# Per-bank handling of score and head products in PSUM, one shared bank allocator, and a re-spread, re-tuned schedule of the QKV and output-projection side work

A Trainium2 kernel in raw Bass, reviewed for correctness before it was run.

## The reference

~~~python
import numpy as np
import jax
import jax.numpy as jnp
def _softmax(x, axis=-1):
    return jax.nn.softmax(x, axis=axis)
def _gelu(x):
    return jax.nn.gelu(x, approximate=True)
def _silu(x):
    return jax.nn.silu(x)
def _sigmoid(x):
    return jax.nn.sigmoid(x)
def _layernorm(x, axis=-1, eps=1e-05):
    m = jnp.mean(x, axis=axis, keepdims=True)
    v = jnp.var(x, axis=axis, keepdims=True)
    return (x - m) / jnp.sqrt(v + eps)
def _scatter_add(tgt, idx, src, axis=0):
    return tgt.at[idx].add(src)
def _segment_sum(src, seg, n):
    return jax.ops.segment_sum(src, seg, n)
kernel_name = 'mk_macaron_d1_jaxref_r8_d4f7f5'
def setup_inputs(seed: int=0):
    np.random.seed(seed)
    _w = jnp.asarray
    def _L0_attn_setup():
        import jax, jax.numpy as jnp
        import numpy as np
        import math
        N_HEADS = 16
        def _rope_cache(seq_len, head_dim, dtype):
            half = head_dim // 2
            inv_freq = 1.0 / 10000.0 ** (jnp.arange(half, dtype=jnp.float32) / half)
            t = jnp.arange(seq_len, dtype=jnp.float32)
            freqs = jnp.einsum('t,f->tf', t, inv_freq)
            cos = jnp.repeat(jnp.cos(freqs), 2, axis=-1).astype(dtype)
            sin = jnp.repeat(jnp.sin(freqs), 2, axis=-1).astype(dtype)
            return (cos, sin)
        def _rotate_half(x):
            x1 = x[..., ::2]
            x2 = x[..., 1::2]
            return jnp.stack((-x2, x1), axis=-1).reshape(x.shape)
        key = jax.random.key(seed)
        ks = jax.random.split(key, 5)
        B, T, D = (2, 256, 256)
        s = 1.0 / math.sqrt(D)
        return {'x': jax.random.normal(ks[0], (B, T, D), dtype=jnp.float32), 'Wq': jax.random.normal(ks[1], (D, D), dtype=jnp.float32) * s, 'Wk': jax.random.normal(ks[2], (D, D), dtype=jnp.float32) * s, 'Wv': jax.random.normal(ks[3], (D, D), dtype=jnp.float32) * s, 'Wo': jax.random.normal(ks[4], (D, D), dtype=jnp.float32) * s}
    _L0_attn_in = _L0_attn_setup()
    def _L0_ffn_setup():
        import jax, jax.numpy as jnp
        import numpy as np
        HIDDEN = 256
        INTER = 704
        B, S = (2, 256)
        def _ternary(key, shape):
            return jax.random.randint(key, shape, -1, 2).astype(jnp.float32)
        key = jax.random.key(seed)
        ks = jax.random.split(key, 7)
        x = jax.random.normal(ks[0], (B, S, HIDDEN), dtype=jnp.float32)
        gate_w = _ternary(ks[1], (INTER, HIDDEN))
        up_w = _ternary(ks[2], (INTER, HIDDEN))
        down_w = _ternary(ks[3], (HIDDEN, INTER))
        gate_s = jax.random.uniform(ks[4], (INTER,), minval=0.01, maxval=0.1, dtype=jnp.float32)
        up_s = jax.random.uniform(ks[5], (INTER,), minval=0.01, maxval=0.1, dtype=jnp.float32)
        down_s = jax.random.uniform(ks[6], (HIDDEN,), minval=0.01, maxval=0.1, dtype=jnp.float32)
        return {'x': x, 'gate_w': gate_w, 'up_w': up_w, 'down_w': down_w, 'gate_s': gate_s, 'up_s': up_s, 'down_s': down_s}
    _L0_ffn_in = _L0_ffn_setup()
    _d = {'L0_attn_x': _L0_attn_in['x'], 'L0_attn_Wq': _L0_attn_in['Wq'], 'L0_attn_Wk': _L0_attn_in['Wk'], 'L0_attn_Wv': _L0_attn_in['Wv'], 'L0_attn_Wo': _L0_attn_in['Wo'], 'L0_ffn_gate_w': _L0_ffn_in['gate_w'], 'L0_ffn_up_w': _L0_ffn_in['up_w'], 'L0_ffn_down_w': _L0_ffn_in['down_w'], 'L0_ffn_gate_s': _L0_ffn_in['gate_s'], 'L0_ffn_up_s': _L0_ffn_in['up_s'], 'L0_ffn_down_s': _L0_ffn_in['down_s']}
    _x0 = _d['L0_attn_x']
    _d['L0_attn_x'] = jax.random.normal(jax.random.fold_in(jax.random.key(seed), 1), (4, 1024, 256), dtype=_x0.dtype)
    del _x0
    return _d
def reference(L0_attn_x, L0_attn_Wq, L0_attn_Wk, L0_attn_Wv, L0_attn_Wo, L0_ffn_gate_w, L0_ffn_up_w, L0_ffn_down_w, L0_ffn_gate_s, L0_ffn_up_s, L0_ffn_down_s):
    def _L0_attn_ref(x, Wq, Wk, Wv, Wo):
        import jax, jax.numpy as jnp
        import numpy as np
        import math
        N_HEADS = 16
        def _rope_cache(seq_len, head_dim, dtype):
            half = head_dim // 2
            inv_freq = 1.0 / 10000.0 ** (jnp.arange(half, dtype=jnp.float32) / half)
            t = jnp.arange(seq_len, dtype=jnp.float32)
            freqs = jnp.einsum('t,f->tf', t, inv_freq)
            cos = jnp.repeat(jnp.cos(freqs), 2, axis=-1).astype(dtype)
            sin = jnp.repeat(jnp.sin(freqs), 2, axis=-1).astype(dtype)
            return (cos, sin)
        def _rotate_half(x):
            x1 = x[..., ::2]
            x2 = x[..., 1::2]
            return jnp.stack((-x2, x1), axis=-1).reshape(x.shape)
        B, T, D = x.shape
        H = N_HEADS
        hd = D // H
        def proj(W):
            return (x @ W.T).reshape(B, T, H, hd).transpose(0, 2, 1, 3)
        q, k, v = (proj(Wq), proj(Wk), proj(Wv))
        cos, sin = _rope_cache(T, hd, x.dtype)
        q = q * cos + _rotate_half(q) * sin
        k = k * cos + _rotate_half(k) * sin
        att = jnp.einsum('bhqd,bhkd->bhqk', q, k) / math.sqrt(hd)
        mask = jnp.triu(jnp.full((T, T), -jnp.inf, dtype=att.dtype), k=1)
        att = jax.nn.softmax(att + mask, axis=-1)
        out = jnp.einsum('bhqk,bhkd->bhqd', att, v)
        out = out.transpose(0, 2, 1, 3).reshape(B, T, D)
        return out @ Wo.T
    def _L0_ffn_ref(x, gate_w, up_w, down_w, gate_s, up_s, down_s):
        import jax, jax.numpy as jnp
        import numpy as np
        HIDDEN = 256
        INTER = 704
        B, S = (2, 256)
        def _ternary(key, shape):
            return jax.random.randint(key, shape, -1, 2).astype(jnp.float32)
        b, s, h = x.shape
        xf = x.reshape(b * s, h)
        g = jnp.einsum('th,ih->ti', xf, gate_w) * gate_s
        u = jnp.einsum('th,ih->ti', xf, up_w) * up_s
        hdn = jax.nn.silu(g) * u
        out = jnp.einsum('ti,hi->th', hdn, down_w) * down_s
        return out.reshape(b, s, -1)
    x = L0_attn_x
    x = x + 0.5 * _L0_ffn_ref(_layernorm(x, axis=-1), L0_ffn_gate_w, L0_ffn_up_w, L0_ffn_down_w, L0_ffn_gate_s, L0_ffn_up_s, L0_ffn_down_s)
    x = x + _L0_attn_ref(_layernorm(x, axis=-1), L0_attn_Wq, L0_attn_Wk, L0_attn_Wv, L0_attn_Wo)
    x = x + 0.5 * _L0_ffn_ref(_layernorm(x, axis=-1), L0_ffn_gate_w, L0_ffn_up_w, L0_ffn_down_w, L0_ffn_gate_s, L0_ffn_up_s, L0_ffn_down_s)
    return x
_drawn_inputs = setup_inputs
def setup_inputs(seed=0):
    import zlib
    import numpy as np
    out = dict(_drawn_inputs(seed))
    spreads = {}
    factors = {}
    for name, (base, spread) in spreads.items():
        noise = np.random.default_rng([zlib.crc32(name.encode()), seed]).standard_normal(out[name].shape)
        drawn = base * np.exp(spread * noise) if base else spread * noise
        out[name] = jnp.asarray(drawn.astype(out[name].dtype))
    for name, factor in factors.items():
        out[name] = (out[name] * factor).astype(out[name].dtype)
    return out
~~~

## The kernel before

This version passed the check below.

Parts that the change does not touch are left out, as marked.

~~~python
from contextlib import ExitStack
import numpy as np
import concourse.bass as bass
from concourse import mybir
from concourse.alu_op_type import AluOpType as ALU
F32 = mybir.dt.float32
F32R = mybir.dt.float32r
BF16 = mybir.dt.bfloat16
ACT = mybir.ActivationFunctionType
AX = mybir.AxisListType.X
AXY = mybir.AxisListType.XY
P = 128
B, T, D = 4, 1024, 256
H, HD = 16, 16
INTER = 704
NT = B * T // P
BT = T // P
NI = 6
GUW = 2 * INTER
NG = 4
EPS = 1e-5
BIG = 1e30
WG_COLS = [(0, 384), (384, 768), (768, 1152), (1152, GUW)]
WD_ROWS = [(0, 3), (3, NI)]
def spread(steps, a, z):
    return [(a + (z - a) * (i + 0.5) / len(steps), s) for i, s in enumerate(steps)]
def qkv_steps(b, pr):
    out = [("a_stats", b, 0), ("a_norm", b, 0)] if pr == 0 else []
    out += [("a_turn", b, pr), ("qk", b, pr, 0), ("qk", b, pr, 1)]
# ... lines 30 to 32 left out
    return out + [("val", b, pr)]
def oproj_steps(b, pr):
    return [("o_turn", b, pr), ("proj", b, pr)]
def score_steps(gr, c2):
# ... lines 37 to 76 left out
    return 512 - max(j - 4 * c2, 0) * P
def side_steps(gr):
    b, g = divmod(gr, NG)
    plan = []
    if gr + 2 < 4 * NG:
        plan += [(STACK_AT, ("stack", gr + 2, 0)), (STACK_AT, ("stack", gr + 2, 1)), (STACK_AT, ("move", gr + 2))]
    side = []
    if b + 1 < B:
        for pr in ((0, 1), (2, 3), (), ())[g]:
            side += qkv_steps(b + 1, pr)
    if b:
        for pr in ((), (), (0, 1), (2, 3))[g - 2 if b == B - 1 else g]:
            side += oproj_steps(b - 1, pr)
    plan += spread(side, SIDE_FROM, SIDE_TO)
    if gr == 0:
        plan += [(0.0, ("move", 1)), (0.05, ("values_ones", 1)), (0.05, ("keys_ones", 1)), (STACK_AT, ("keys_ones", 2))]
    if gr == 4 * NG - 3:
        plan += [(0.6, ("load_gu", 2)), (0.6, ("load_down", 2))]
    if gr == 4 * NG - 2:
        plan += spread(ffn_weights(2), 0.0, 0.9)
# ... lines 97 to 99 left out
def early_steps():
    plan = [(FIRST_FROM, ("values_ones", 0)), (FIRST_FROM, ("keys_ones", 0))]
    plan += spread([s for pr in range(4) for s in qkv_steps(0, pr)], FIRST_FROM, FIRST_TO)
    plan += [(FIRST_TO, ("stack", 0, 0)), (FIRST_TO, ("stack", 0, 1)), (FIRST_TO, ("move", 0))]
    plan += [(SECOND_STACK, ("stack", 1, 0)), (SECOND_STACK, ("stack", 1, 1)), (SECOND_STACK, ("move_q", 1))]
    return sorted(plan, key=lambda x: x[0])
STACK_AT = 0.317
SIDE_FROM = 0
SIDE_TO = 0.818
SCORES_AHEAD = 0.039
HEAD_LATER = 0.349
SCORE_LATER = 0.334
HEAD_REST = 0
SCORE_REST = 0.73
SCORE_PULL = 4.4
SIDE_PULL = 9.86
WEIGH_LATER = 0.467
SAME_MODE = 0.112
SIDE_LATER = 0.272
TURN_LATER = 0.351
SIDE_EARLY = 0.152
SCORES_MOST = 0.03
FIRST_FROM = -6.22
FIRST_TO = -4.34
SECOND_STACK = -1.55
FIRST_SCORES_FROM = -1.61
FIRST_SCORES_TO = -0.617
FFN_PER_HEADS = 0.616
FFN_LATER = 0.267
NORM_EARLY = -0.462
FIRST_PULL = 0.617
PE_KINDS = ("head", "score", "weigh", "rows", "divide", "stack", "a_turn", "o_turn", "qk", "val", "proj", "gu", "xpose", "down")
class Schedule:
    def __init__(self):
        self.out = []
        self.pe = self.act = self.dve = self.pool = self.sp = 0.0
        self.mode = None
        self.free = [0.0] * 8
        self.bank = {}
        self.done = {}
        self.weighing = False
    def banks(self, n):
        if n == 2:
            return min([(0, 1), (2, 3), (4, 5)], key=lambda bs: max(self.free[b] for b in bs))
        return (min(range(7), key=lambda b: (self.free[b], b != 6)),)
    def two(self):
        return tuple(sorted(range(7 if self.weighing else 8), key=lambda b: (self.free[b], b < 6))[:2])
    def needs(self, kind, a):
        if kind == "head":
            return [("rows", a[0], a[1]), ("move", a[0])]
        if kind == "score":
            return [("move", a[0])]
        if kind == "weigh":
# ... lines 153 to 162 left out
            return [("a_norm" if kind == "a_turn" else "a_stats", *a)]
        if kind == "o_turn":
            return [("on", NG * a[0] + g, a[1] // 2) for g in range(NG)]
        if kind == "qk":
            return [("lh", *a[:2])] + ([("g", 4 * a[0] - 3)] if a[0] else [])
        if kind == "val":
            return [("lh", *a)]
        if kind == "proj":
            return [("olh", *a)]
        if kind in ("move", "move_q"):
            return [("g", a[0])]
        if kind == "ln_stats" and a[0] == 2:
            return [("xp", a[1] // 2, 2 * (a[1] % 2) + i) for i in range(2)]
# ... lines 176 to 186 left out
    def start(self, step):
# ... lines 188 to 193 left out
        else:
            ready = max([self.done[k] for k in self.needs(kind, a)] + [0.0])
        if kind == "weigh":
            if a[2] == 0:
                ready = max(ready, self.free[7])
        elif kind in ("gu", "down"):
            x, y = self.two()
            ready = max(ready, self.free[x], self.free[y] - (0.9 if kind == "gu" else 0.24))
        else:
            ready = max([ready] + [self.free[b] for b in self.banks(2 if kind in ("head", "score") else 1)])
        return max(self.pe + (0.09 if mode != self.mode else 0.0), ready + 0.03), mode
    def put(self, step):
        kind, a = step[0], step[1:]
# ... lines 207 to 212 left out
        if kind in ("head", "score"):
# ... lines 214 to 216 left out
            self.pe = t + 0.012 + 0.00042 * nn + (0.107 if new else 0.0)
            end = self.pe + 0.21
            if kind == "score" and a[1] // 4 == a[2]:
                self.pe += 0.1
                end += 0.1
            if kind == "head":
                self.act = max(self.act, end) + 0.052 + 0.00167 * n
                f = self.act + 0.12
                u = a[:3]
                if a[3] == 1:
                    if a[2] >= 4 * a[1]:
                        self.pool = max(self.pool, f + 0.04) + 0.64
                        f = self.pool
                    self.done["p", *u] = f + 0.04
                for b in bs:
                    self.free[b] = self.act + 0.15
            else:
                self.dve = max(self.dve, end) + 0.066 + 0.0021 * n
                for b in bs:
                    self.free[b] = self.dve + 0.12
        elif kind == "gu":
            gate, up = self.two()
            self.bank["gate", *a] = (gate,)
            self.pe = t + 0.91
            self.act = max(self.act, self.pe + 0.21) + 0.57
            self.free[gate] = self.act + 0.15
            if a[2] < 5:
                self.bank["up", *a] = (up,)
# ... lines 245 to 250 left out
                self.pool = max(self.pool, self.act + 0.15) + 1.3
                self.done["low", *a] = self.pool + 0.05
            else:
                self.dve = max(self.dve, self.act + 0.15) + 0.6
                self.done["low", *a] = self.dve + 0.12
        elif kind == "down":
            x, y = self.two()
            self.bank["down", *a, 0], self.bank["down", *a, 1] = (x,), (y,)
            self.pe = t + 5.2
            for pr, b in ((0, x), (1, y)):
                self.dve = max(self.dve, self.pe - 0.24 + 0.24 * pr + 0.21) + 0.6
                self.free[b] = self.dve + 0.12
                self.pool = max(self.pool, self.dve + 0.12) + 1.3
# ... lines 264 to 323 left out
def schedule(before):
# ... lines 325 to 343 left out
    scores = []
    for gr in range(4 * NG):
        for c2 in range(2):
            scores += [s for _, s in score_steps(gr, c2)] + [("shift", gr, c2)]
    sweight = sum(n for c2 in range(2) for n, _ in score_steps(1, c2))
    side = early_steps() + [(gr + x, s) for gr in range(4 * NG) for x, s in side_steps(gr)]
    urgent = []
    h = w = 0
    fh = -left
    f2 = 0.0
    fs = -1.0
    while True:
        while scores and scores[0][0] != "score":
# ... lines 357 to 436 left out
def psum_banks(order, chosen):
    rings = {"gu": [0, 1, 2, 3], "xpose": [4, 5]}
    at = dict.fromkeys(rings, -1)
    bank, before, held = {}, {}, {}
    def put(product, *bs):
        bank[product] = bs
        before[product] = list(dict.fromkeys(held[b] for b in bs if b in held))
        held.update(dict.fromkeys(bs, product))
    def take(ring, product):
        if product in chosen:
            put(product, *chosen[product])
# ... lines 448 to 450 left out
    for s in order:
        kind = s[0]
        if kind == "gu":
            take("gu", ("gate", *s[1:]))
            if s[3] < 5:
                take("gu", ("up", *s[1:]))
        elif kind == "down":
            for pr in range(2):
                put((*s, pr), *chosen[*s, pr])
        elif kind == "flag_all":
            put(s, 6)
        elif kind == "weigh":
            if s[3] == 0:
                put(("weigh", s[1], s[2]), 7)
        elif kind in PE_KINDS:
            take("xpose", s)
    return bank, before
SIGNALS = {
    "pe_xT": {"xpose": 1}, "act_xh": {"xpose": 1}, "dve_xl": {"xpose": 1},
    "dve_bn_f": {"ln_stats": 8}, "dve_var_f": {"ln_stats": 2}, "pool_rstd_f": {"ln_stats": 2}, "act_xn_f": {"ln_norm": 1},
    "act_silu": {"gu": 1}, "dve_h": {"gu": 1}, "act_hh": {"cast": 1},
    "dve_bn_a": {"a_stats": 4}, "dve_var_a": {"a_stats": 2}, "pool_rstd_a": {"a_stats": 2}, "act_xn_a": {"a_norm": 2},
    "pe_lT": {"a_turn": 1, "o_turn": 1}, "act_lh": {"a_turn": 1, "o_turn": 1}, "dve_ll": {"a_turn": 1, "o_turn": 1},
    "pe_proj": {"qk": 1, "val": 2, "proj": 2}, "dve_rope": {"qk": 2}, "pool_r": {"qk": 8}, "act_v": {"val": 1},
    "pe_zT": {"stack": 1}, "act_gh": {"stack": 1}, "dve_gl": {"stack": 1},
    "pe_s": {"score": 1}, "dve_max": {"score": 1}, "pe_nT": {"rows": 1}, "act_nt": {"rows": 4},
    "pe_st": {"head": 1}, "act_exp": {"head": 1}, "pe_pv": {"weigh": 1},
    "act_wh": {"split_gu": 1, "split_down": 1, "split_qkv": 1, "split_o": 1},
    "pool_wl": {"split_gu": 1, "split_down": 1, "split_qkv": 1, "split_o": 1},
    "pe_oT": {"divide": 1}, "dve_rc": {"divide": 1}, "dve_on": {"divide": 1}, "dve_xp": {"proj": 1},
    "pool_vone": {"values_ones": 1},
}
def counts(order):
# ... lines 484 to 486 left out
    n = dict.fromkeys(table, 0)
    def add(name, key, by=1):
        n[name] += by
        table[name][key] = n[name]
# ... lines 491 to 530 left out
def macaron(nc, x_in, wgu, wd, wqkv, wo, gsc, usc, dsc, ident_in, cos_in, sin_in, mask_in, out):
    ctx = ExitStack()
    with ctx:
# ... lines 534 to 548 left out
        def sem(name):
            if name not in sems:
                sems[name] = ctx.enter_context(nc.semaphore(name))
            return sems[name]
        def upto(name, *step):
            return sem(name), table[name][step]
        psum = ctx.enter_context(nc.psum_tensor("psum", [P, 8, 512], F32))
        X = place("X", [P, NT, D])
        IDT = place("IDT", [P, P])
        COS = place("COS", [P, BT, HD])
        SIN = place("SIN", [P, BT, HD])
        MASK = place("MASK", [P, 4, P], BF16)
        DS = place("DS", [P, D])
        GS = place("GS", [P, NI])
        US = place("US", [P, NI])
        NH = place("NH", [P, 4])
        ONE = place("ONE", [P, 1])
        FL = place("FL", [P, 16])
        FS = place("FS", [1, 1])
        FLAG = place("FLAG", [1, 2], mybir.dt.int32)
        WQH = place("WQH", [P, 2, 768], F32R)
        WQL = place("WQL", [P, 2, 768], F32R)
        WOH = place("WOH", [P, 2, D], F32R)
        WOL = place("WOL", [P, 2, D], F32R)
        raw = cursor[0]
        R = [place(f"R{i}", [P, BT, 2, 64]) for i in range(4)]
        V = [place("V0", [P, BT, 288])]
        raw_end = cursor[0]
        XNA = place("XNa", [P, 2, D])
        LH = place("LH", [P, 2, 2, P], F32R)
        LL = place("LL", [P, 2, 2, P], F32R)
# ... lines 580 to 585 left out
        Q = [place("Q0", [P, 2, T], F32R)]
        K = [place("K0", [P, 2, T], F32R)]
# ... lines 588 to 595 left out
        GH = place("GH", [P, T], F32R)
        GL = place("GL", [P, T], F32R)
        pt0 = cursor[0]
        PT = [place(f"PT{i}", [P, 4, 512]) for i in range(3)]
        on0 = cursor[0]
        ON = [place(f"ON{i}", [P, BT, D]) for i in range(2)]
        os0 = cursor[0]
        OS = place("OS", [P, 512])
        NMT = place("NMT", [16, 512], F32R)
        NP = [place(f"NP{i}", [P, 2, 8, 4]) for i in range(2)]
        NM = [place(f"NM{i}", [P, 2, 4, 32], F32R) for i in range(2)]
        RC = place("RC", [P, 16])
        SCORE_REST = place("STa", [P, 2, 6])
        MV = place("MVa", [P, 2, 2])
        VE = place("VEa", [P, 2])
        RS = place("RSa", [P, 2])
        NA = place("NAa", [P, 2])
        NB = place("NBa", [P, 2])
        STF = place("STf", [P, 4, 6])
        MVF = place("MVf", [P, 4, 2])
        VEF = place("VEf", [P, 4])
        RSF = place("RSf", [P, 4])
        NAF = place("NAf", [P, 4])
        NBF = place("NBf", [P, 4])
# ... lines 620 to 657 left out
        F = {ph: Ffn(ph) for ph in (1, 2)}
        MASKF = place("MASKF", [P, 4, P], at=rot)
        xsrc = x_in.rearrange("b (t p) d -> p (b t) d", p=P)
        xdst = out.rearrange("b (t p) d -> p (b t) d", p=P)
        def bank(*product):
            return psum[:, bank_of[product][0], :]
        def bank_pair(*product):
            a, b = bank_of[product]
            return psum[:, a:b + 1, :]
        def gu_range(i):
            return (slice(0, P), slice(0, P)) if i < 5 else (slice(0, 64), slice(64, P))
        def wait_bank(eng, *product):
            for old in bank_before[product]:
                kind = old[0]
                if kind == "xpose":
                    eng.wait_ge(*upto("dve_xl", *old))
                elif kind == "gate" and old[3] < 5:
                    eng.wait_ge(*upto("act_silu", "gu", *old[1:]))
                elif kind in ("gate", "up"):
                    eng.wait_ge(*upto("dve_h", "gu", *old[1:]))
                elif kind == "down":
                    eng.wait_ge(*upto("dve_t2", *old[1:]))
                elif kind == "flag_all":
                    eng.wait_ge(sem("dve_flag"), 8)
                elif kind in ("a_turn", "o_turn"):
                    eng.wait_ge(*upto("dve_ll", *old))
                elif kind == "qk":
                    eng.wait_ge(*upto("dve_rope", *old))
                elif kind == "val":
                    eng.wait_ge(*upto("act_v", *old))
                elif kind == "stack":
                    eng.wait_ge(*upto("dve_gl", *old))
                elif kind == "score":
                    eng.wait_ge(*upto("dve_max", *old))
                elif kind == "rows":
                    eng.wait_ge(*upto("act_nt", *old))
                elif kind == "head":
                    eng.wait_ge(*upto("act_exp", *old))
                elif kind == "weigh":
                    eng.wait_ge(*upto("act_o", *old[1:]))
                elif kind == "divide":
                    eng.wait_ge(*upto("dve_on", *old))
                else:
                    assert kind == "proj", old
                    eng.wait_ge(*upto("dve_xp", *old))
        def wait_low(eng, ph, c, i):
            eng.wait_ge(*upto("pool_hl" if low_on_pool(c, i) else "dve_hl", "cast", ph, c, i))
# ... lines 705 to 713 left out
        def wait_first_gate_up(eng):
            eng.wait_ge(*upto("pe_gu", "gate", 1, 7, 5))
        def wait_first_down(eng):
            eng.wait_ge(*upto("pe_dn", 1, 7, 1))
# ... lines 718 to 726 left out
        def wait_heads(eng, gr):
            eng.wait_ge(*upto("pe_st", "head", gr, 1, 7, 1))
        def wait_qk_free(eng, gr):
            if gr >= 3:
# ... lines 731 to 753 left out
        def wait_x_parts_free(eng, ph, c):
            if c:
                eng.wait_ge(*upto("pe_gu", "gate", ph, c - 1, 5))
            elif ph == 2:
                eng.wait_ge(*upto("dma_qk", "move", 4 * NG - 1))
        def wait_h_parts_free(eng, ph, c):
            if c:
                eng.wait_ge(*upto("pe_dn", ph, c - 1, 1))
            elif ph == 2:
                wait_heads(eng, 4 * NG - 3)
                wait_heads(eng, 4 * NG - 2)
        def wait_probabilities(eng, gr, c2, j):
            if j >= 4 * c2:
                eng.wait_ge(*upto("pool_mask", gr, c2, j))
            else:
                eng.wait_ge(*upto("act_exp", "head", gr, c2, j, 1))
        def wait_rows_free(eng, step):
            n = rows_steps.index(step)
# ... lines 772 to 793 left out
        def tensor_program(pe, steps, general):
            for step in steps:
# ... lines 796 to 805 left out
                elif kind == "gu":
                    ph, c, i = a
                    m = F[ph]
                    for which in range(2 if i < 5 else 1):
                        product = (("gate", "up")[which], *a)
                        col = 2 * P * i + which * P
                        part = next(n for n, (lo, hi) in enumerate(WG_COLS) if lo <= col < hi)
                        pe.wait_ge(*upto("act_wh", "split_gu", ph, part))
                        pe.wait_ge(*upto("pool_wl", "split_gu", ph, part))
                        wait_bank(pe, *product)
                        parts = [(m.WGH, m.XH, 0), (m.WGL, m.XH, 0), (m.WGH, m.XL, 0),
                                 (m.WGH, m.XH, 1), (m.WGL, m.XH, 1), (m.WGH, m.XL, 1)]
                        for n, (w, x, kt) in enumerate(parts):
                            pe.wait_ge(*upto("dve_xl" if x is m.XL else "act_xh", "xpose", ph, c, kt))
                            if w is m.WGH or general:
                                ins = nc.tensor.matmul(bank(*product), w[:, kt, col:col + P], x[:, kt, :],
                                                       start=n == 0, stop=n == 5)
                        ins.then_inc(sem("pe_gu"), 1)
                elif kind == "down":
                    down_program(pe, step, general)
                elif kind == "flag_all":
                    pe.wait_ge(sem("dve_flag"), 7)
                    pe.wait_ge(sem("pool_const"), 2)
                    wait_bank(pe, *step)
                    nc.tensor.matmul(bank(*step)[0:1, 0:6], ONE[:, 0:1], FL[:, 8:14], start=True, stop=True).then_inc(
                        sem("pe_flag"), 1)
                elif kind == "mark" and a[0] == 0:
# ... lines 833 to 836 left out
                elif kind == "o_turn":
                    b, pr = a
                    pe.wait_ge(*upto("dve_on", "divide", NG * b + NG - 1, pr // 2))
                    turn_rows(pe, step, lambda i, kt: ON[b % 2][:, 2 * pr + i, kt * P:(kt + 1) * P])
                elif kind == "qk":
# ... lines 842 to 864 left out
                elif kind == "stack":
                    gr, half = a
                    b = gr // NG
                    dst = bank(*step)
                    pe.wait_ge(*upto("pool_r", "qk", b, 2 * half, 1))
                    pe.wait_ge(*upto("pool_r", "qk", b, 2 * half + 1, 1))
                    wait_bank(pe, *step)
                    for i in range(4):
                        src = R[gr % 6][:, 4 * half + i, :, :].rearrange("p a n -> p (a n)")
                        ins = nc.tensor.transpose(dst[:, i * P:(i + 1) * P], src, IDT[:, :])
                    ins.then_inc(sem("pe_zT"), 1)
                elif kind == "score":
                    gr, t, ch, p = a
                    q, k = Q[gr % 3], K[gr % 3]
                    diagonal = ch == t // 4
                    n = (t % 4 + 1) * P if diagonal else 512
                    nn = max(n, 256)
                    dst = bank_pair(*step)
                    pe.wait_ge(*upto("dma_qk", "move", gr))
                    if diagonal:
                        pe.wait_ge(sem("pool_tab"), 1)
                    wait_bank(pe, *step)
                    for hh in range(2):
                        rows = slice(64 * hh, 64 * hh + 48)
                        ins = nc.tensor.matmul(dst[:, hh, 0:nn], q[rows, p, t * P:(t + 1) * P],
                                               k[rows, p, ch * 512:ch * 512 + nn], start=True, stop=not diagonal)
                    if diagonal:
                        for half in range(2):
                            for hh in range(2):
                                rows = slice(64 * hh, 64 * hh + 64)
                                ins = nc.tensor.matmul(dst[:, hh, n - P + 64 * half:n], MASK[rows, half, :],
                                                       MASK[rows, 2 + half, 64 * half:P], start=False, stop=half == 1)
                    ins.then_inc(sem("pe_s"), 1)
                elif kind == "rows":
                    gr, c2 = a
                    pe.wait_ge(*upto("dve_nm", "shift", gr, c2))
                    wait_bank(pe, *step)
                    nc.tensor.transpose(bank(*step)[:, 0:P], f32(NM[gr % 2][:, c2, :, :]).rearrange("p t n -> p (t n)"),
                                        IDT[:, :]).then_inc(sem("pe_nT"), 1)
                elif kind == "head":
                    gr, c2, j, p = a
                    q, k = Q[gr % 3], K[gr % 3]
                    base = min(max(j - 4 * c2, 0) * P, 256)
                    dst = bank_pair(*step)
                    pe.wait_ge(sem(f"dma_one{gr % 3}"), 32)
                    pe.wait_ge(*rows_sent(gr, c2))
                    pe.wait_ge(*upto("dma_qk", "move", gr))
                    wait_bank(pe, *step)
                    for hh in range(2):
                        rows = slice(64 * hh, 64 * hh + 50)
                        ins = nc.tensor.matmul(dst[:, hh, base:512], k[rows, p, j * P:(j + 1) * P],
                                               q[rows, p, 512 * c2 + base:512 * c2 + 512], start=True, stop=True)
                    ins.then_inc(sem("pe_st"), 1)
                elif kind == "weigh":
                    gr, c2, j = a
                    b, g = divmod(gr, NG)
                    skip = max(j - 4 * c2, 0) * P
                    if j == 0:
                        wait_bank(pe, "weigh", gr, c2)
                    wait_probabilities(pe, gr, c2, j)
                    pe.wait_ge(*upto("act_v", "val", b, 3))
                    for h in (3, 2, 1, 0):
                        col = 17 * (4 * g + h)
                        ins = nc.tensor.matmul(
                            bank("weigh", gr, c2)[32 * h:32 * h + 32, skip:512], V[b % 2][:, j, col:col + 32],
                            PT[head_units.index(a) % 3][:, h, 0:512 - skip], start=j == 0, stop=j == 4 * c2 + 3)
                    ins.then_inc(sem("pe_pv"), 1)
                elif kind == "divide":
                    pe.wait_ge(*upto("act_o", *a))
                    wait_bank(pe, *step)
                    for i in range(4):
                        ins = nc.tensor.transpose(bank(*step)[:, i * P:(i + 1) * P], OS[:, i * P:(i + 1) * P], IDT[:, :])
                    ins.then_inc(sem("pe_oT"), 1)
        def down_program(pe, step, general):
            ph, c = step[1:]
            m = F[ph]
            for i in range(NI):
# ... lines 942 to 947 left out
                for pr in range(2):
# ... lines 949 to 958 left out
                    if i == NI - 1:
                        ins.then_inc(sem("pe_dn"), 1)
        def scalar_program(act):
            sc = nc.scalar
            for step in order:
                kind, a = step[0], step[1:]
                if kind == "loads":
                    sc.dma_start(IDT[:, :], ident_in).then_inc(sem("dma_id"), 16)
                elif kind == "split_gu":
                    m, c = F[a[0]], slice(*WG_COLS[a[1]])
                    act.wait_ge(sem(f"dma_rg{a[1]}_f{a[0]}"), 16)
                    sc.activation(m.WGH[:, :, c], m.RG[:, :, c], ACT.Copy).then_inc(sem("act_wh"), 1)
                elif kind == "split_down":
                    m, c = F[a[0]], slice(*WD_ROWS[a[1]])
                    act.wait_ge(sem(f"dma_rd{a[1]}_f{a[0]}"), 16)
                    sc.activation(m.WDH[:, c, :], m.RD[:, c, :], ACT.Copy).then_inc(sem("act_wh"), 1)
                elif kind == "split_qkv":
                    act.wait_ge(sem("dma_rq"), 16)
                    sc.activation(WQH[:, :, :], F[1].RQ[:, :, :], ACT.Copy).then_inc(sem("act_wh"), 1)
                elif kind == "split_o":
                    act.wait_ge(sem("dma_ro"), 16)
                    sc.activation(WOH[:, :, :], F[1].RO[:, :, :], ACT.Copy).then_inc(sem("act_wh"), 1)
                elif kind == "ln_norm":
                    ph, c, i = a
                    if i == 0 and c:
                        act.wait_ge(*upto("pe_xT", "xpose", ph, c - 1, 1))
                    elif i == 0 and ph == 2:
                        wait_heads(act, 4 * NG - 3)
                    act.wait_ge(*upto("pool_rstd_f", "ln_stats", ph, c))
                    wait_x(act, 2 * ph - 1, 4 * c + i)
# ... lines 989 to 999 left out
                elif kind == "xpose":
                    ph, c, kt = a
                    act.wait_ge(*upto("pe_xT", *step))
                    wait_x_parts_free(act, ph, c)
                    sc.activation(F[ph].XH[:, kt, :], bank(*step), ACT.Copy).then_inc(sem("act_xh"), 1)
                elif kind == "gu":
                    ph, c, i = a
                    gp_, up_ = gu_range(i)
                    n = gu_tiles[a]
                    act.wait_ge(*upto("pe_gu", "gate", *a))
                    act.wait_ge(sem("dma_sc"), 32)
                    if n >= 2:
# ... lines 1012 to 1014 left out
                    sc.activation(F[ph].G[n % 2][up_, :], bank("gate", *a)[gp_, :], ACT.Silu,
                                  scale=GS[gp_, i:i + 1]).then_inc(sem("act_silu"), 1)
                elif kind == "cast":
                    ph, c, i = a
                    up_ = gu_range(i)[1]
                    act.wait_ge(*upto("dve_h", "gu", *a))
                    wait_h_parts_free(act, ph, c)
                    sc.activation(F[ph].HH[up_, i, :], F[ph].HF[gu_tiles[a] % 2][up_, :], ACT.Copy).then_inc(
                        sem("act_hh"), 1)
                elif kind in ("a_turn", "o_turn"):
                    b4 = bank(*step).rearrange("p (k i n) -> p k i n", k=2, i=2)
                    act.wait_ge(*upto("pe_lT", *step))
                    wait_lh_free(act, step)
                    sc.activation(LH[:, :, :, :], b4, ACT.Copy).then_inc(sem("act_lh"), 1)
                elif kind == "val":
                    b, pr = a
                    act.wait_ge(*upto("pe_proj", *step))
                    act.wait_ge(*upto("pool_vone", "values_ones", b % 2))
                    if b >= 2:
                        act.wait_ge(*upto("pe_pv", "weigh", NG * (b - 2) + NG - 1, 1, 7))
                    sc.activation(V[b % 2][:, 2 * pr:2 * pr + 2, 0:272].rearrange("p a (h n) -> p a h n", n=17)[:, :, :, 0:16],
                                  bank(*step).rearrange("p (a h n) -> p a h n", a=2, n=16), ACT.Copy).then_inc(sem("act_v"), 1)
                elif kind == "stack":
                    gr, half = a
                    act.wait_ge(*upto("pe_zT", *step))
                    wait_pieces_free(act, gr)
                    sc.activation(GH[:, 512 * half:512 * half + 512], bank(*step), ACT.Copy).then_inc(sem("act_gh"), 1)
                elif kind == "rows":
                    act.wait_ge(*upto("pe_nT", *step))
                    wait_rows_free(act, step)
                    for i in range(4):
                        sc.activation(NMT[0:8, i * P:(i + 1) * P], bank(*step)[32 * i:32 * i + 8, 0:P], ACT.Copy).then_inc(
                            sem("act_nt"), 1)
                elif kind == "head":
                    gr, c2, j, p = a
                    skip = max(j - 4 * c2, 0) * P
                    n = head_units.index(a[:3])
                    act.wait_ge(*upto("pe_st", *step))
                    if n >= 3:
                        act.wait_ge(*upto("pe_pv", "weigh", *head_units[n - 3]))
                    else:
                        wait_first_gate_up(act)
                    sc.activation(PT[n % 3][:, 2 * p:2 * p + 2, 0:512 - skip], bank_pair(*step)[:, :, skip:512], ACT.Exp,
                                  scale=0.25).then_inc(sem("act_exp"), 1)
                elif kind == "weigh" and a[2] == 4 * a[1] + 3:
                    gr, c2, j = a
                    act.wait_ge(*upto("pe_pv", *step))
                    if (gr, c2) == (0, 0):
                        wait_first_t2(act)
                    else:
                        act.wait_ge(*upto("pe_oT", "divide", *((gr, 0) if c2 else (gr - 1, 1))))
                    sc.activation(OS[:, :], bank("weigh", gr, c2), ACT.Copy).then_inc(sem("act_o"), 1)
        def layernorm_stats(dve, stage, tiles, st, mv, ve, na, tag, done):
            n = len(tiles)
# ... lines 1069 to 1076 left out
            nc.vector.tensor_scalar(na[:, 0:n], mv[:, 0:n, 0], -1.0, None, ALU.mult).then_inc(sem("dve_var" + tag), 1)
        def residual(dve, ph, c, pr, product):
            v = nc.vector
            n = residuals[ph].index((ph, c, pr))
# ... lines 1081 to 1085 left out
            elif ph == 2:
                wait_heads(dve, 4 * NG - 2)
            v.scalar_tensor_tensor(t2[:, :, :], product, 0.5, DS[:, :].unsqueeze(1).broadcast_to([P, 2, D]), ALU.mult,
                                   ALU.mult).then_inc(sem("dve_t2"), 1)
# ... lines 1090 to 1094 left out
        def vector_program(dve):
            v = nc.vector
            for step in order:
# ... lines 1098 to 1111 left out
                elif kind == "gu":
# ... lines 1113 to 1117 left out
                    dve.wait_ge(*upto("act_silu", *step))
                    dve.wait_ge(*upto("pe_gu", "up" if i < 5 else "gate", *a))
                    dve.wait_ge(sem("dma_sc"), 32)
                    if n >= 2:
# ... lines 1122 to 1126 left out
                elif kind == "cast" and not low_on_pool(*a[1:]):
# ... lines 1128 to 1130 left out
                    dve.wait_ge(*upto("act_hh", *step))
                    v.tensor_tensor(dst, m.HF[gu_tiles[a] % 2][up_, :], f32(m.HH[up_, i, :]), ALU.subtract).then_inc(
                        sem("dve_hl"), 1)
                elif kind == "down":
                    for pr in range(2):
                        residual(dve, *a, pr, bank(*step, pr).rearrange("p (a b) -> p a b", a=2))
                elif kind == "flag_part":
# ... lines 1138 to 1144 left out
                    v.tensor_reduce(out=FL[:, n:n + 1], in_=f32(low), axis=AXY, op=ALU.max,
                                    apply_absolute_value=True).then_inc(sem("dve_flag"), 1)
                elif kind == "flag_parts":
                    dve.wait_ge(sem("dve_flag"), 6)
                    v.tensor_scalar(FL[:, 8:14], FL[:, 0:6], 0.0, None, ALU.not_equal).then_inc(sem("dve_flag"), 1)
                elif kind == "flag_all":
                    dve.wait_ge(sem("pe_flag"), 1)
                    v.tensor_reduce(out=FS[0:1, 0:1], in_=bank(*step)[0:1, 0:6], axis=AX, op=ALU.add).then_inc(
                        sem("dve_flag"), 1)
                    dve.wait_ge(sem("dve_flag"), 8)
# ... lines 1155 to 1184 left out
                    n = slice(512 * half, 512 * half + 512)
                    v.tensor_tensor(GL[:, n], bank(*step), f32(GH[:, n]), ALU.subtract).then_inc(sem("dve_gl"), 1)
                elif kind == "score":
                    gr, t, ch, p = a
                    diagonal = ch == t // 4
                    n = (t % 4 + 1) * P if diagonal else 512
                    dve.wait_ge(*upto("pe_s", *step))
                    if gr >= 2:
                        dve.wait_ge(*upto("dve_nm", "shift", gr - 2, 1))
                    v.tensor_reduce(out=NP[gr % 2][:, 0 if diagonal else 1, t, 2 * p:2 * p + 2],
                                    in_=bank_pair(*step)[:, :, 0:n], axis=AX, op=ALU.max, negate=True).then_inc(
                        sem("dve_max"), 1)
                elif kind == "shift":
                    gr, c2 = a
                    np_, t = NP[gr % 2], slice(4 * c2, 4 * c2 + 4)
                    parts = NM[gr % 2][:, :, :, 0:8].rearrange("p c t (h j) -> p c t h j", j=2)
                    last = [s for _, s in score_steps(gr, c2)][-1]
                    done = table["dve_nm"][step]
                    dve.wait_ge(*upto("dve_max", *last))
                    if c2:
                        v.tensor_tensor(np_[:, 0, t, :], np_[:, 0, t, :], np_[:, 1, t, :], ALU.min).then_inc(sem("dve_nm"), 1)
                        dve.wait_ge(sem("dve_nm"), done - 2)
                    dve.wait_ge(sem("pool_nm"), 2)
                    if gr >= 2:
                        dve.wait_ge(*upto("pe_nT", "rows", gr - 2, 1))
                    v.tensor_copy(parts[:, c2, :, :, 0], np_[:, 0, t, :]).then_inc(sem("dve_nm"), 1)
                    dve.wait_ge(sem("dve_nm"), done - 1)
# ... lines 1212 to 1237 left out
        def pool_program(pool):
# ... lines 1239 to 1244 left out
            for step in order:
# ... lines 1246 to 1269 left out
                elif kind == "split_qkv":
                    pool.wait_ge(sem("dma_tab"), 48)
                    gp.tensor_copy(MASK[:, :, :], MASKF[:, :, :]).then_inc(sem("pool_tab"), 1)
                    pool.wait_ge(*upto("act_wh", *step))
                    gp.tensor_tensor(WQL[:, :, :], F[1].RQ[:, :, :], f32(WQH[:, :, :]), ALU.subtract).then_inc(sem("pool_wl"), 1)
# ... lines 1275 to 1444 left out
def kernel(**inputs):
# ... lines 1446 to 1487 left out
    args = [nc.dram_tensor(n, v.shape, mybir.dt.from_np(v.dtype), kind="ExternalInput").ap() for n, v in arrays.items()]
    out = nc.dram_tensor("out", (B, T, D), F32, kind="ExternalOutput").ap()
# ... lines 1490 to 1493 left out
~~~

## The change

Each score and head step used to own an adjacent pair of PSUM banks and to release both with one wide reduction or exponential. The change gives each half its own bank, its own semaphore increment and its own consumer instruction, so TensorE can refill the first bank while the second is still being drained. With pairs gone, one allocator picks the banks that free up earliest for the products it places, bank 7 included while `weighing` is false. The QKV and output-projection work of neighbouring batches is spread over wider stretches of the head schedule, with newly tuned constants.

~~~diff
--- before.py
+++ after.py
@@ -79,16 +79,12 @@
     b, g = divmod(gr, NG)
     plan = []
     if gr + 2 < 4 * NG:
         plan += [(STACK_AT, ("stack", gr + 2, 0)), (STACK_AT, ("stack", gr + 2, 1)), (STACK_AT, ("move", gr + 2))]
-    side = []
-    if b + 1 < B:
-        for pr in ((0, 1), (2, 3), (), ())[g]:
-            side += qkv_steps(b + 1, pr)
-    if b:
-        for pr in ((), (), (0, 1), (2, 3))[g - 2 if b == B - 1 else g]:
-            side += oproj_steps(b - 1, pr)
-    plan += spread(side, SIDE_FROM, SIDE_TO)
+    if g == 0 and b + 1 < B:
+        plan += spread([s for pr in range(4) for s in qkv_steps(b + 1, pr)], QKV_FROM if b else 0.1, QKV_TO)
+    if g == 0 and b:
+        plan += spread([s for pr in range(4) for s in oproj_steps(b - 1, pr)], *((OUT_FROM, OUT_TO) if b + 1 < B else (LAST_OUT_FROM, LAST_OUT_TO)))
     if gr == 0:
         plan += [(0.0, ("move", 1)), (0.05, ("values_ones", 1)), (0.05, ("keys_ones", 1)), (STACK_AT, ("keys_ones", 2))]
     if gr == 4 * NG - 3:
         plan += [(0.6, ("load_gu", 2)), (0.6, ("load_down", 2))]
@@ -102,33 +98,37 @@
     plan += spread([s for pr in range(4) for s in qkv_steps(0, pr)], FIRST_FROM, FIRST_TO)
     plan += [(FIRST_TO, ("stack", 0, 0)), (FIRST_TO, ("stack", 0, 1)), (FIRST_TO, ("move", 0))]
     plan += [(SECOND_STACK, ("stack", 1, 0)), (SECOND_STACK, ("stack", 1, 1)), (SECOND_STACK, ("move_q", 1))]
     return sorted(plan, key=lambda x: x[0])
-STACK_AT = 0.317
-SIDE_FROM = 0
-SIDE_TO = 0.818
-SCORES_AHEAD = 0.039
-HEAD_LATER = 0.349
-SCORE_LATER = 0.334
-HEAD_REST = 0
-SCORE_REST = 0.73
-SCORE_PULL = 4.4
-SIDE_PULL = 9.86
-WEIGH_LATER = 0.467
-SAME_MODE = 0.112
-SIDE_LATER = 0.272
-TURN_LATER = 0.351
-SIDE_EARLY = 0.152
-SCORES_MOST = 0.03
-FIRST_FROM = -6.22
-FIRST_TO = -4.34
-SECOND_STACK = -1.55
-FIRST_SCORES_FROM = -1.61
-FIRST_SCORES_TO = -0.617
-FFN_PER_HEADS = 0.616
-FFN_LATER = 0.267
-NORM_EARLY = -0.462
-FIRST_PULL = 0.617
+STACK_AT = 0.213
+QKV_FROM = -0.288
+QKV_TO = 1.8
+OUT_FROM = 2.012
+OUT_TO = 3.876
+LAST_OUT_FROM = 0.257
+LAST_OUT_TO = 2.112
+SCORES_AHEAD = 0.066
+HEAD_LATER = 0.563
+SCORE_LATER = 0.533
+HEAD_REST = 0.334
+SCORE_REST = 0.984
+SCORE_PULL = 4.075
+SIDE_PULL = 1
+WEIGH_LATER = 0.505
+SAME_MODE = 0.066
+SIDE_LATER = 0.44
+TURN_LATER = 0.462
+SIDE_EARLY = 0.49
+SCORES_MOST = 0.147
+FIRST_FROM = -5.699
+FIRST_TO = -3.611
+SECOND_STACK = -1.623
+FIRST_SCORES_FROM = -2.39
+FIRST_SCORES_TO = -0.211
+FFN_PER_HEADS = 0.774
+FFN_LATER = 0.661
+NORM_EARLY = -0.432
+FIRST_PULL = 0.901
 PE_KINDS = ("head", "score", "weigh", "rows", "divide", "stack", "a_turn", "o_turn", "qk", "val", "proj", "gu", "xpose", "down")
 class Schedule:
     def __init__(self):
         self.out = []
@@ -138,13 +138,9 @@
         self.bank = {}
         self.done = {}
         self.weighing = False
     def banks(self, n):
-        if n == 2:
-            return min([(0, 1), (2, 3), (4, 5)], key=lambda bs: max(self.free[b] for b in bs))
-        return (min(range(7), key=lambda b: (self.free[b], b != 6)),)
-    def two(self):
-        return tuple(sorted(range(7 if self.weighing else 8), key=lambda b: (self.free[b], b < 6))[:2])
+        return tuple(sorted(range(7 if self.weighing else 8), key=lambda b: self.free[b])[:n])
     def needs(self, kind, a):
         if kind == "head":
             return [("rows", a[0], a[1]), ("move", a[0])]
         if kind == "score":
@@ -165,9 +161,9 @@
             return [("on", NG * a[0] + g, a[1] // 2) for g in range(NG)]
         if kind == "qk":
             return [("lh", *a[:2])] + ([("g", 4 * a[0] - 3)] if a[0] else [])
         if kind == "val":
-            return [("lh", *a)]
+            return [("lh", *a)] + ([("os", NG * (a[0] - 2) + NG - 1, 1)] if a[0] > 1 else [])
         if kind == "proj":
             return [("olh", *a)]
         if kind in ("move", "move_q"):
             return [("g", a[0])]
@@ -196,9 +192,9 @@
         if kind == "weigh":
             if a[2] == 0:
                 ready = max(ready, self.free[7])
         elif kind in ("gu", "down"):
-            x, y = self.two()
+            x, y = self.banks(2)
             ready = max(ready, self.free[x], self.free[y] - (0.9 if kind == "gu" else 0.24))
         else:
             ready = max([ready] + [self.free[b] for b in self.banks(2 if kind in ("head", "score") else 1)])
         return max(self.pe + (0.09 if mode != self.mode else 0.0), ready + 0.03), mode
@@ -219,24 +215,26 @@
             if kind == "score" and a[1] // 4 == a[2]:
                 self.pe += 0.1
                 end += 0.1
             if kind == "head":
-                self.act = max(self.act, end) + 0.052 + 0.00167 * n
+                self.act = max(self.act, end)
+                for b in bs:
+                    self.act += 0.052 + 0.000835 * n
+                    self.free[b] = self.act + 0.15
                 f = self.act + 0.12
                 u = a[:3]
                 if a[3] == 1:
                     if a[2] >= 4 * a[1]:
                         self.pool = max(self.pool, f + 0.04) + 0.64
                         f = self.pool
                     self.done["p", *u] = f + 0.04
+            else:
+                self.dve = max(self.dve, end)
                 for b in bs:
-                    self.free[b] = self.act + 0.15
-            else:
-                self.dve = max(self.dve, end) + 0.066 + 0.0021 * n
-                for b in bs:
+                    self.dve += 0.066 + 0.00105 * n
                     self.free[b] = self.dve + 0.12
         elif kind == "gu":
-            gate, up = self.two()
+            gate, up = self.banks(2)
             self.bank["gate", *a] = (gate,)
             self.pe = t + 0.91
             self.act = max(self.act, self.pe + 0.21) + 0.57
             self.free[gate] = self.act + 0.15
@@ -253,9 +251,9 @@
             else:
                 self.dve = max(self.dve, self.act + 0.15) + 0.6
                 self.done["low", *a] = self.dve + 0.12
         elif kind == "down":
-            x, y = self.two()
+            x, y = self.banks(2)
             self.bank["down", *a, 0], self.bank["down", *a, 1] = (x,), (y,)
             self.pe = t + 5.2
             for pr, b in ((0, x), (1, y)):
                 self.dve = max(self.dve, self.pe - 0.24 + 0.24 * pr + 0.21) + 0.6
@@ -346,8 +344,9 @@
         for c2 in range(2):
             scores += [s for _, s in score_steps(gr, c2)] + [("shift", gr, c2)]
     sweight = sum(n for c2 in range(2) for n, _ in score_steps(1, c2))
     side = early_steps() + [(gr + x, s) for gr in range(4 * NG) for x, s in side_steps(gr)]
+    side.sort(key=lambda x: x[0])
     urgent = []
     h = w = 0
     fh = -left
     f2 = 0.0
@@ -456,8 +455,11 @@
                 take("gu", ("up", *s[1:]))
         elif kind == "down":
             for pr in range(2):
                 put((*s, pr), *chosen[*s, pr])
+        elif kind in ("score", "head"):
+            for hh in range(2):
+                put((*s, hh), chosen[s][hh])
         elif kind == "flag_all":
             put(s, 6)
         elif kind == "weigh":
             if s[3] == 0:
@@ -472,10 +474,10 @@
     "dve_bn_a": {"a_stats": 4}, "dve_var_a": {"a_stats": 2}, "pool_rstd_a": {"a_stats": 2}, "act_xn_a": {"a_norm": 2},
     "pe_lT": {"a_turn": 1, "o_turn": 1}, "act_lh": {"a_turn": 1, "o_turn": 1}, "dve_ll": {"a_turn": 1, "o_turn": 1},
     "pe_proj": {"qk": 1, "val": 2, "proj": 2}, "dve_rope": {"qk": 2}, "pool_r": {"qk": 8}, "act_v": {"val": 1},
     "pe_zT": {"stack": 1}, "act_gh": {"stack": 1}, "dve_gl": {"stack": 1},
-    "pe_s": {"score": 1}, "dve_max": {"score": 1}, "pe_nT": {"rows": 1}, "act_nt": {"rows": 4},
-    "pe_st": {"head": 1}, "act_exp": {"head": 1}, "pe_pv": {"weigh": 1},
+    "pe_s": {"score": 2}, "dve_max": {"score": 2}, "pe_nT": {"rows": 1}, "act_nt": {"rows": 4},
+    "pe_st": {"head": 2}, "act_exp": {"head": 2}, "pe_pv": {"weigh": 1},
     "act_wh": {"split_gu": 1, "split_down": 1, "split_qkv": 1, "split_o": 1},
     "pool_wl": {"split_gu": 1, "split_down": 1, "split_qkv": 1, "split_o": 1},
     "pe_oT": {"divide": 1}, "dve_rc": {"divide": 1}, "dve_on": {"divide": 1}, "dve_xp": {"proj": 1},
     "pool_vone": {"values_ones": 1},
@@ -551,8 +553,10 @@
                 sems[name] = ctx.enter_context(nc.semaphore(name))
             return sems[name]
         def upto(name, *step):
             return sem(name), table[name][step]
+        def one_of_two(name, *part):
+            return sem(name), table[name][part[:-1]] - 1 + part[-1]
         psum = ctx.enter_context(nc.psum_tensor("psum", [P, 8, 512], F32))
         X = place("X", [P, NT, D])
         IDT = place("IDT", [P, P])
         COS = place("COS", [P, BT, HD])
@@ -660,11 +664,8 @@
         xsrc = x_in.rearrange("b (t p) d -> p (b t) d", p=P)
         xdst = out.rearrange("b (t p) d -> p (b t) d", p=P)
         def bank(*product):
             return psum[:, bank_of[product][0], :]
-        def bank_pair(*product):
-            a, b = bank_of[product]
-            return psum[:, a:b + 1, :]
         def gu_range(i):
             return (slice(0, P), slice(0, P)) if i < 5 else (slice(0, 64), slice(64, P))
         def wait_bank(eng, *product):
             for old in bank_before[product]:
@@ -687,13 +688,13 @@
                     eng.wait_ge(*upto("act_v", *old))
                 elif kind == "stack":
                     eng.wait_ge(*upto("dve_gl", *old))
                 elif kind == "score":
-                    eng.wait_ge(*upto("dve_max", *old))
+                    eng.wait_ge(*one_of_two("dve_max", *old))
                 elif kind == "rows":
                     eng.wait_ge(*upto("act_nt", *old))
                 elif kind == "head":
-                    eng.wait_ge(*upto("act_exp", *old))
+                    eng.wait_ge(*one_of_two("act_exp", *old))
                 elif kind == "weigh":
                     eng.wait_ge(*upto("act_o", *old[1:]))
                 elif kind == "divide":
                     eng.wait_ge(*upto("dve_on", *old))
@@ -878,24 +879,27 @@
                     q, k = Q[gr % 3], K[gr % 3]
                     diagonal = ch == t // 4
                     n = (t % 4 + 1) * P if diagonal else 512
                     nn = max(n, 256)
-                    dst = bank_pair(*step)
+                    dst = [bank(*step, hh) for hh in range(2)]
                     pe.wait_ge(*upto("dma_qk", "move", gr))
                     if diagonal:
                         pe.wait_ge(sem("pool_tab"), 1)
-                    wait_bank(pe, *step)
                     for hh in range(2):
                         rows = slice(64 * hh, 64 * hh + 48)
-                        ins = nc.tensor.matmul(dst[:, hh, 0:nn], q[rows, p, t * P:(t + 1) * P],
+                        wait_bank(pe, *step, hh)
+                        ins = nc.tensor.matmul(dst[hh][:, 0:nn], q[rows, p, t * P:(t + 1) * P],
                                                k[rows, p, ch * 512:ch * 512 + nn], start=True, stop=not diagonal)
+                        if not diagonal:
+                            ins.then_inc(sem("pe_s"), 1)
                     if diagonal:
                         for half in range(2):
                             for hh in range(2):
                                 rows = slice(64 * hh, 64 * hh + 64)
-                                ins = nc.tensor.matmul(dst[:, hh, n - P + 64 * half:n], MASK[rows, half, :],
+                                ins = nc.tensor.matmul(dst[hh][:, n - P + 64 * half:n], MASK[rows, half, :],
                                                        MASK[rows, 2 + half, 64 * half:P], start=False, stop=half == 1)
-                    ins.then_inc(sem("pe_s"), 1)
+                                if half == 1:
+                                    ins.then_inc(sem("pe_s"), 1)
                 elif kind == "rows":
                     gr, c2 = a
                     pe.wait_ge(*upto("dve_nm", "shift", gr, c2))
                     wait_bank(pe, *step)
@@ -904,18 +908,17 @@
                 elif kind == "head":
                     gr, c2, j, p = a
                     q, k = Q[gr % 3], K[gr % 3]
                     base = min(max(j - 4 * c2, 0) * P, 256)
-                    dst = bank_pair(*step)
                     pe.wait_ge(sem(f"dma_one{gr % 3}"), 32)
                     pe.wait_ge(*rows_sent(gr, c2))
                     pe.wait_ge(*upto("dma_qk", "move", gr))
-                    wait_bank(pe, *step)
                     for hh in range(2):
                         rows = slice(64 * hh, 64 * hh + 50)
-                        ins = nc.tensor.matmul(dst[:, hh, base:512], k[rows, p, j * P:(j + 1) * P],
-                                               q[rows, p, 512 * c2 + base:512 * c2 + 512], start=True, stop=True)
-                    ins.then_inc(sem("pe_st"), 1)
+                        wait_bank(pe, *step, hh)
+                        nc.tensor.matmul(bank(*step, hh)[:, base:512], k[rows, p, j * P:(j + 1) * P],
+                                         q[rows, p, 512 * c2 + base:512 * c2 + 512], start=True, stop=True).then_inc(
+                            sem("pe_st"), 1)
                 elif kind == "weigh":
                     gr, c2, j = a
                     b, g = divmod(gr, NG)
                     skip = max(j - 4 * c2, 0) * P
@@ -1048,15 +1051,16 @@
                 elif kind == "head":
                     gr, c2, j, p = a
                     skip = max(j - 4 * c2, 0) * P
                     n = head_units.index(a[:3])
-                    act.wait_ge(*upto("pe_st", *step))
                     if n >= 3:
                         act.wait_ge(*upto("pe_pv", "weigh", *head_units[n - 3]))
                     else:
                         wait_first_gate_up(act)
-                    sc.activation(PT[n % 3][:, 2 * p:2 * p + 2, 0:512 - skip], bank_pair(*step)[:, :, skip:512], ACT.Exp,
-                                  scale=0.25).then_inc(sem("act_exp"), 1)
+                    for hh in range(2):
+                        act.wait_ge(*one_of_two("pe_st", *step, hh))
+                        sc.activation(PT[n % 3][:, 2 * p + hh, 0:512 - skip], bank(*step, hh)[:, skip:512], ACT.Exp,
+                                      scale=0.25).then_inc(sem("act_exp"), 1)
                 elif kind == "weigh" and a[2] == 4 * a[1] + 3:
                     gr, c2, j = a
                     act.wait_ge(*upto("pe_pv", *step))
                     if (gr, c2) == (0, 0):
@@ -1187,14 +1191,15 @@
                 elif kind == "score":
                     gr, t, ch, p = a
                     diagonal = ch == t // 4
                     n = (t % 4 + 1) * P if diagonal else 512
-                    dve.wait_ge(*upto("pe_s", *step))
                     if gr >= 2:
                         dve.wait_ge(*upto("dve_nm", "shift", gr - 2, 1))
-                    v.tensor_reduce(out=NP[gr % 2][:, 0 if diagonal else 1, t, 2 * p:2 * p + 2],
-                                    in_=bank_pair(*step)[:, :, 0:n], axis=AX, op=ALU.max, negate=True).then_inc(
-                        sem("dve_max"), 1)
+                    for hh in range(2):
+                        dve.wait_ge(*one_of_two("pe_s", *step, hh))
+                        v.tensor_reduce(out=NP[gr % 2][:, 0 if diagonal else 1, t, 2 * p + hh:2 * p + hh + 1],
+                                        in_=bank(*step, hh)[:, 0:n], axis=AX, op=ALU.max, negate=True).then_inc(
+                            sem("dve_max"), 1)
                 elif kind == "shift":
                     gr, c2 = a
                     np_, t = NP[gr % 2], slice(4 * c2, 4 * c2 + 4)
                     parts = NM[gr % 2][:, :, :, 0:8].rearrange("p c t (h j) -> p c t h j", j=2)
~~~

## The check

The check is the build for the chip, then a run in the instruction-level simulator with its race detector on. The run must end, and the outputs must be finite and agree with the reference within bounds. The ways it can end:

A. it passes
B. a data race: two accesses to the same memory (SBUF, PSUM or DRAM) that nothing orders, a PSUM bank conflict among them
C. a semaphore race: a wait that different increments can meet, or an increment or clear that is not ordered with a wait and can change what the wait sees
D. deadlock or hang: instructions wait on each other for ever, whether the build finds the cycle, the simulator stops, or the run times out
E. NaN or inf turns up in an output or on the way
F. wrong values: finite, but they differ from the reference by more than the check allows
G. a read of memory that was never written or still holds another tile's data, or an access out of bounds
H. the build refuses the kernel: no space, an operand or instruction that the hardware rules do not allow, or a check of the builder such as low-precision accumulation
I. the chip stops the program with an error

## The review, before the run

**Bank bookkeeping.** `psum_banks` now files `put((*s, hh), chosen[s][hh])`. `bank(*step, hh)` and `wait_bank(pe, *step, hh)` look up the same tuple. `banks(2)` slices a sorted range, so the two banks of a step are distinct. `held` follows every physical bank, so a new owner always waits for the last one. Safe.

**Increments against waits.** `SIGNALS` gives 2 per step to `pe_s`, `dve_max`, `pe_st` and `act_exp`.
- `one_of_two` yields `table - 1 + hh`, so if the step ends at count 48, half 0 waits for 47 and half 1 for 48.
- Head: each matmul carries one `then_inc`, giving 2.
- Score off the diagonal: one increment per `hh`, giving 2.
- Score on the diagonal: the first two matmuls carry none. The mask loop increments only at `half == 1`, for `hh` 0 then 1, giving 2 in the right order. At the first increment, both mask matmuls of bank 0 are done.
- ACT and DVE each issue two instructions in `hh` order, one increment each.
- Each semaphore is raised by one in-order engine. The peak is 24 × 16 × 2 = 768.

**Older waits on these names.** `wait_heads`, `wait_probabilities` and the shift's `upto("dve_max", *last)` use the full step count, so they cover both halves.

**PSUM conflicts.** DVE or ACT may read half 0 while TensorE writes half 1, but the banks differ. `wait_bank` for half 0 is released only by the instruction that read that bank. No accumulation group of a score or head shares a bank with another, so its `start=True` clears nothing live (the Trainium skill's PSUM page says it clears bits over the whole bank).

**Bank 7.** Single products, scores and heads may now take it while `weighing` is false. The weigh at `j == 0` still calls `wait_bank`, whose branches cover every PE product kind. Its first matmul spans columns 0 to 512 with `start`, so stale contents do not matter.

**Shapes.** The reduction reads `[P, n]` and writes `[P, 1]` at `2 * p + hh`. The activation writes `PT[...][:, 2 * p + hh, 0:512 - skip]` from `skip:512`. `base <= skip`, so only written columns are read. PT reuse still waits for `pe_pv` of unit `n - 3`.

**Side order.** The plans now run past their own group, and `side.sort` restores order stably, so stack, stack, move ties hold.
- LH and LL are shared by `a_turn` and `o_turn`, so some interleavings could close a cycle of waits.
- Relative to group 4b, the last `o_turn` is at 3.527 and its `proj` at 3.760.
- With 24 steps (taking the left-out part of `qkv_steps` to add the later stats and norms), the next QKV run has `a_stats` at 3.756, `a_norm` at 3.843 and `a_turn` at 3.930. Only the statistics step slips ahead of `proj`, so the order of turns is unchanged.
- The R ring needs stack 4b+1, nominally at 4b−0.787. QKV starts at 4b−0.288, and `needs("qk")` asks for `g`.
- The last QKV step lies below 1.8, before the next batch's first stack at 2.213.
- ON is read by `o_turn` until about 3.53, and the divide that overwrites it comes after 4.

**Least trusted place.** This is the agreement between the issue order and the real waits, since parts of the scheduler are not shown. `QKV_FROM = -0.288` with `SIDE_EARLY = 0.49` could put `val` before weigh `(4b-1, 1, 7)`, while ACT waits for that weigh's `pe_pv`: a possible deadlock. The new `("os", ...)` need closes this, provided the left-out code records that key, which `divide` very plausibly already uses. A `move` could also precede the last heads of group gr−3. If it sits on the SP queue, as the schedule's `sp` clock suggests, those heads' own rows have already been sent, so no cycle follows.

**Numerics.** The arithmetic per element is unchanged.

Chances: A 0.74, B 0.06, C 0.03, D 0.10, E 0.01, F 0.02, G 0.01, H 0.03, I 0.00.

Forecast: A

## The result

The version passed the check. It also gave the right result on a Trainium2 chip.

## Why

No run with a part left out is shown. The reasons below are read from the code, with the pass and the chip run agreeing.

**Two banks per score or head step.** Safety does not rest on the estimated `self.free` times. `psum_banks` walks the issue order, and `put((*s, hh), chosen[s][hh])` records, for each half, whichever product last held that physical bank. `wait_bank(pe, *step, hh)` then stands directly before that half's first matmul. The recorded holder is always an earlier product, so the wait points backwards, except where that holder is a weighted sum still running, which is released after its last weigh (see Bank 7). Because `banks` slices a sorted list of distinct numbers, the second half cannot take the first half's bank and clear its bits with `start=True`.

**Counts.** `SIGNALS` now gives 2 to `pe_s`, `dve_max`, `pe_st` and `act_exp`, and every program issues two increments per step.
- If a step ends at 48, `table[name][part[:-1]] - 1 + part[-1]` gives 47 for half 0 and 48 for half 1.
- The diagonal score is the delicate case. The base matmuls carry no increment there (`if not diagonal:`), and the mask loop increments only under `if half == 1:`, bank 0 first.
- Incrementing on the base matmuls too would have made four per step. DVE could then have reduced a bank before its mask was added (not run).
- Waits on a whole step, such as the shift's `upto("dve_max", *last)`, still get the second half's value.

**Bank 7.** Scores, heads and single products may now use it, but only under `range(7 if self.weighing else 8)`. The weigh calls `wait_bank` at `j == 0`, and its first matmul covers columns 0 to 512 with `start=j == 0`. Suppose a product were given bank 7 between the first and last weigh of one `(gr, c2)`. In TensorE's order that product stands before the last weigh. It would wait for `act_o`, which follows the last weigh, so TensorE would wait for work behind itself (not run). Apart from `self.weighing = False` in `__init__`, the lines that set `weighing` are left out.

**Values of later batches.** Batch 2 reuses `V[0]`, and its QKV plan now starts at 4 − 0.288 = 3.712, inside group 3's stretch. ACT's copy for `val` waits for `pe_pv` of weigh `(3, 1, 7)`. If that copy stood in ACT's order before the exponentials of group 3's last heads, the weigh would wait for exponentials behind the copy, and the copy for the weigh. The added need `("os", NG * (a[0] - 2) + NG - 1, 1)` names that same group 3, second half, and its condition `a[0] > 1` matches ACT's `if b >= 2`.

**Order of side work.** Plans now reach beyond their own group: the output-projection stretch ends 3.876 groups after the start of the group that plans it. `side.sort(key=lambda x: x[0])` puts them back in time order. Unsorted, stacks planned at `STACK_AT` in the next groups would stand in the list behind output-projection steps planned later (what the scheduler would do then is not run). The sort is stable, so the two stacks and the move of a group keep their sequence when their times tie.

**Values.** The new reduction writes column `2 * p + hh`, and the new exponential writes `PT[...][:, 2 * p + hh, ...]`. These are the places that the pair forms filled, so the arithmetic per element is unchanged.

**Not settled.** The main loop of `schedule`, the place where `os` is recorded, the use of `SIDE_EARLY`, the body of `wait_lh_free` and most of `wait_qk_free` are left out. The pass shows that this one order runs without a race or deadlock. It does not show which of the order, the constants and the added need were each necessary.

## On a chip

A simulator pass leaves engine timing open: on a chip, two engines in one bank and quadrant at once end in an error status and often wrong data, and the written-bits start as the previous kernel left them (the Trainium skill's page "PSUM — Partial Sum Buffer"). In the code shown, `wait_bank` together with the consumers' own waits is there to guard against the first, and the `start` flag on the first matmuls of each accumulated product against the second. The chip run gave the right result, which covers the timings it met.

## The review in hindsight

The forecast was right. The deciding step was reading the bookkeeping, not the time model: "`held` follows every physical bank, so a new owner always waits for the last one." With the two increments per step counted out on TensorE, ACT and DVE, that answers the race and count questions for the changed PSUM handling that is printed.

The review also named a place where the new plan could have closed a cycle, `val` against the last weigh of two batches earlier, and found the added `os` need that answers it. It could have gone one step further with numbers. With the 24 steps it assumed, 2.088 / 24 = 0.087 apart, the first `val` is planned at −0.288 + 0.087 × 5.5 ≈ 0.19 after group 4b starts, or at −0.288 + 0.087 × 7.5 ≈ 0.36 if the left-out lines put the next stats and norm before it. Position alone therefore leaves a margin smaller than `SIDE_EARLY = 0.49`, if that constant is in the same unit, which the left-out lines would show. That is a reason to take the need as more than decoration, though no run without it is shown.

## What to carry to other kernels

When a paired resource is split into halves, recount every semaphore: the increments per step on each producer path, the value each half waits for, and the older waits that must still mean both halves. Check that the increment sits on the last instruction that writes that half, above all where a second pass accumulates into it. When a schedule is spread more widely, look for reused buffers that were kept safe only by their place in the order, and for the explicit dependency that now replaces it.
